# A change to a kernel

A Trainium2 kernel in raw Bass. Each change is traced through the code before it is run; then its result is given, and at the end why.

## The inputs

The reference program's inputs, by name, type and shape:

~~~text
x: float32 [2, 1024, 256]
ctx_768: float32 [2, 77, 192]
mask_BxS2_bf1: bool [2, 77]
g_xattn: float32 [2]
g_ffn: float32 [2]
L0_xattn_Wq: float32 [256, 256]
L0_xattn_bq: float32 [256]
L0_xattn_Wk: float32 [192, 256]
L0_xattn_bk: float32 [256]
L0_xattn_Wv: float32 [192, 256]
L0_xattn_bv: float32 [256]
L0_xattn_W1: float32 [256, 512]
L0_xattn_b1: float32 [512]
L0_xattn_W2: float32 [512, 256]
L0_xattn_b2: float32 [256]
L0_ffn_w_gate: float32 [704, 256]
L0_ffn_w_up: float32 [704, 256]
L0_ffn_w_down: float32 [256, 704]
L1_xattn_Wq: float32 [256, 256]
L1_xattn_Wk: float32 [192, 256]
L1_xattn_Wv: float32 [192, 256]
L1_xattn_Wo: float32 [256, 256]
L1_ffn_gate: float32 [256, 8]
L1_ffn_W1: float32 [8, 256, 512]
L1_ffn_b1: float32 [8, 512]
L1_ffn_W2: float32 [8, 512, 256]
L1_ffn_b2: float32 [8, 256]
~~~

## The kernel

This version passes the check below. Parts that the changes do not touch are left out, as marked.

~~~python
from contextlib import ExitStack
import concourse.bass as bass
from concourse import mybir
ALU = mybir.AluOpType
ACT = mybir.ActivationFunctionType
AX = mybir.AxisListType
F32 = mybir.dt.float32
F32R = mybir.dt.float32r
F16 = mybir.dt.float16
BF16 = mybir.dt.bfloat16
I32 = mybir.dt.int32
U8 = mybir.dt.uint8
P = 128
B, N, D = 2, 1024, 256
M, CTX = 77, 192
HEADS = 16
HD = D // HEADS
TOK = B * N
TILES = TOK // P
# ... lines 20 to 22 left out
KD = D // P
KC, CP = 2, CTX // 2
HM = HEADS * M
HPB = 4
SB = HPB * M
NB = HEADS // HPB
PT = -(-HM // P)
HMP = PT * P
PB = 8
HH = HEADS // 2
LOW = 32
SLOT = HD + 1
HID = 512
FH = HID // P
# ... lines 37 to 42 left out
EXPERTS = 8
# ... lines 44 to 55 stand in the diff
WHOLE = 1.5 * 2.0 ** 23
TIES_DOWN = 1.0 - 2.0 ** -22
CREDIT = 4
HEAD0 = [P * j // M for j in range(PT)]
ROWS = [min(P, HM - P * j) for j in range(PT)]
NHEAD = [(P * j + ROWS[j] - 1) // M - HEAD0[j] + 1 for j in range(PT)]
NH_MAX = max(NHEAD)
class Chain:
    def __init__(self, eng, sem):
        self.eng, self.sem, self.origin, self.n = eng, sem, 0, 0
    def done(self, ins):
        ins.then_inc(self.sem, 1)
        self.n += 1
        return self.origin + self.n
    def wait(self, value):
        self.eng.wait_ge(self.sem, value)
    def link(self, ins):
        self.wait(self.done(ins))
    def loop(self, i, per):
        self.before = self.origin + self.n
# ... lines 76 to 79 left out
def wait(eng, sem, count):
    if isinstance(count, int) and count <= 0:
        return
    eng.wait_ge(sem, count + CREDIT)
def bcast(ap, dim, n):
    a = ap.unsqueeze(dim)
    return a.broadcast_to([n if d == dim else s for d, s in enumerate(a.shape)])
def build(nc, I, out):
    with ExitStack() as ctx:
        def sb(name, shape, dt, stack=ctx):
            return stack.enter_context(nc.sbuf_tensor(name, shape, dt))
        def sem(name):
            return ctx.enter_context(nc.semaphore(name))
        def sems(prefix, names):
            return {n: sem(f"{prefix}_{n}") for n in names.split()}
        ps = ctx.enter_context(nc.psum_tensor("ps", [P, 8, 512], F32))
        x_sb = sb("x_sb", [P, TILES, D], F32)
        ident = sb("ident", [P, P], F32)
# ... lines 98 to 100 left out
        gates = sb("gates", [P, 4], F32)
# ... lines 102 to 106 left out
        shift1 = sb("shift1", [P, TILES], F32)
# ... lines 108 to 116 stand in the diff
        aT_lo = sb("aT_lo", [P, KD, TOK], F32R, att)
        wq_hi = sb("wq_hi", [P, 2, KD, D], F32R, att)
# ... lines 119 to 125 left out
        bq_col = sb("bq_col", [P, KD], F32, att)
# ... lines 127 to 134 stand in the diff
        ctxT = sb("ctxT", [CP, KC, B * M], F32, prep)
# ... lines 136 to 140 left out
        spread = sb("spread", [M, HM], BF16, prep)
# ... lines 142 to 157 left out
        work = ExitStack()
        prob = sb("prob", [P, HM], F32, work)
# ... lines 160 to 167 stand in the diff
        q_hi = sb("q_hi", [P, KD, 2 * P], F32R, work)
# ... lines 169 to 205 left out
        fhT_lo = sb("fhT_lo", [P, 2, len(FI), P], F32R, ffn)
# ... lines 207 to 232 stand in the diff
        eb1_now = sb("eb1_now", [P, 2, FH], F32, moe)
        eh = sb("eh", [P, 2, HID], F32, moe)
# ... lines 235 to 260 stand in the diff
                return
            eng.wait_ge(att_s[name], count + n * PER[name] + CREDIT)
        ln = [sem(f"moments{n}") for n in range(4)]
        rs = [sem(f"rstd{n}") for n in range(4)]
# ... lines 265 to 271 stand in the diff
            eng.drain().then_inc(bar, 1)
            eng.wait_ge(bar, 5 * n)
        def credits(eng, names):
            for s in names:
                eng.sem_inc(s, CREDIT)
# ... lines 277 to 281 left out
        def two_parts(ap):
            return ap.bitcast(F32)
        def spread_keys(eng, n, hf, b, hi):
            if hi:
                src, dst = two_parts(kT_hi[:, n, hf, b * M:(b + 1) * M]), kbd_hi
            else:
                src, dst = kT_lo[:, n, hf, b * M:(b + 1) * M], kbd_lo
# ... lines 289 to 303 left out
        def _(sp):
# ... lines 305 to 320 left out
            sp.dma_start(bq_col[:, :], I["L0_xattn_bq_cols"]).then_inc(ld["q"], 16)
            for c in range(4):
                sp.dma_start(x_sb[:, 4 * c:4 * c + 4], xt[:, 4 * c:4 * c + 4]).then_inc(ld[f"x{c}"], 16)
            sp.dma_start(gates[:, 0:2], I["g_xattn"].rearrange("(a n) -> a n", a=1).broadcast_to([P, 2])).then_inc(ld["bias"], 16)
# ... lines 325 to 333 stand in the diff
            sp.dma_start(b2_row[:, :], I["L0_xattn_b2"].rearrange("(a n) -> a n", a=1).broadcast_to([P, D])).then_inc(ld["w2"], 16)
# ... lines 335 to 337 left out
            for n, name in enumerate(("w_gate", "w_up")):
# ... lines 339 to 341 left out
                sp.dma_start(w4[0:INTER - whole, n, W4 - D:], w[whole:]).then_inc(ld["gu"] if n == 0 else ld["up"], 16)
            sp.dma_start(w4[:, 2, 0:2 * INTER].rearrange("p (g k) -> p g k", g=2),
                         I["L0_ffn_w_down"].rearrange("(g p) k -> p g k", p=P)).then_inc(ld["d"], 16)
            barrier(sp, 4)
# ... lines 346 to 373 stand in the diff
                sp.dma_start(ot[:, t], x_sb[:, t]).then_inc(stored, 16)
            sp.wait_ge(stored, 16 * TILES)
# ... lines 376 to 382 stand in the diff
                ch.link(dve.tensor_copy(hi, src))
                return dve.tensor_tensor(lo, src, two_parts(hi), ALU.subtract)
# ... lines 385 to 457 left out
            def attention(n):
# ... lines 459 to 469 left out
                    dve.tensor_tensor(xT_lo[:, :, :], src, two_parts(xT_hi[:, :, :]), ALU.subtract).then_inc(s["xlo"], 1)
                def q_low(p):
                    att_wait(dve, n, "qhi", p + 1)
                    src = ps[:, 7].rearrange("p (k n) -> p k n", k=KD)
                    if n == 0:
                        for k in range(KD):
                            ins = dve.scalar_tensor_tensor(out=q_lo[:, k], in0=src[:, k], scalar=bq_col[:, k:k + 1],
                                                           in1=two_parts(q_hi[:, k]), op0=ALU.add, op1=ALU.subtract)
# ... lines 478 to 496 stand in the diff
                    o = ps[:, 6, 0:HEADS * SLOT].rearrange("p (h d) -> p h d", d=SLOT)
                    ch.link(dve.reciprocal(rsum[:, :], o[:, :, HD]))
                    dve.tensor_tensor(attn[:, :].rearrange("p (h d) -> p h d", d=HD), o[:, :, 0:HD],
                                      bcast(rsum[:, :], 2, HD), ALU.mult).then_inc(s["norm"], 1)
                def o_low(t):
                    att_wait(dve, n, "othi", t + 1)
                    src = ps[:, 6, 0:D].rearrange("p (k n) -> p k n", k=KD)
                    if n == 0:
                        dst, hi = aT_lo[:, :, bass.ds(t * P, P)], aT_hi[:, :, bass.ds(t * P, P)]
                    else:
                        dst, hi = oT_lo[:, :, :], oT_hi[:, :, :]
                    dve.tensor_tensor(dst, src, two_parts(hi), ALU.subtract).then_inc(s["otlo"], 1)
                def residual(t):
                    att_wait(dve, n, "wo", t + 1)
                    dve.scalar_tensor_tensor(out=x_sb[:, t], in0=ps[:, 6, 0:D], scalar=tanh_g[:, 1:2],
# ... lines 512 to 524 stand in the diff
                        q_low(query)
                    if pair is not None:
                        normalise(pair)
                    if back and n:
                        residual(t - 2)
                    if pair is not None:
                        x_low(pair)
# ... lines 532 to 538 stand in the diff
                normalise(0)
                x_low(0)
# ... lines 541 to 547 stand in the diff
                    step(2 * i + 3, query=i + 2)
# ... lines 549 to 574 left out
                    dve.tensor_tensor(x_sb[:, t], x_sb[:, t], upd[:, k], ALU.add).then_inc(ml["res"], 1)
# ... lines 576 to 616 left out
                dve.tensor_tensor(lo, src, two_parts(hi), ALU.subtract).then_inc(fw["lo"], 1)
# ... lines 618 to 668 left out
            for t in range(TILES):
                dve.tensor_scalar(rn[:, t], x_sb[:, t], mv[:, 3, t, 0:1], rstd[:, 3, t:t + 1], ALU.subtract,
# ... lines 671 to 677 stand in the diff
            dve.tensor_copy(E3(logits), ps[:, 6, 0:TILES * EXPERTS].rearrange("p (t e) -> p t e", e=EXPERTS)).then_inc(rt["logits_out"], 1)
            dve.wait_ge(rt["logits_out"], 1)
            top, arg = ls[0], ls[1]
            pick, first, rest, prob_e, second, place = lw[0], lw[1], lw[2], lw[3], lw[5], lw[6]
            ch.link(dve.tensor_reduce(top[:, :], E3(logits), AX.X, ALU.max))
            dve.tensor_tensor(E3(lw[4]), E3(logits), wide(top), ALU.subtract).then_inc(rt["gates"], 1)
# ... lines 684 to 693 left out
            dve.tensor_tensor(both[:, 0:TILES], E3(first), E3(second), ALU.add).then_inc(rt["both"], 1)
            dve.wait_ge(rt["rank"], 1)
            dve.wait_ge(rt["const"], 1)
            need, end, begin = (tiles_of[:, n] for n in range(3))
# ... lines 698 to 703 left out
            ranks = ps[:, 7, 0:TILES * EXPERTS].rearrange("p (t e) -> p t e", e=EXPERTS)
# ... lines 705 to 717 stand in the diff
            ch.link(dve.tensor_tensor(E3(prob_e), E3(prob_e), wide(ls[3]), ALU.mult))
# ... lines 719 to 723 left out
            ch.link(dve.tensor_scalar(ls[2][:, :], ls[2][:, :], 1e-12, None, ALU.max))
# ... lines 725 to 737 stand in the diff
                dve.tensor_tensor(xeT_lo[:, j % 2], src, two_parts(xeT_hi[:, j % 2]), ALU.subtract).then_inc(mo["xlo"], 1)
            def h_split(j):
# ... lines 740 to 742 left out
                flat = lambda a: a[:, j % 2].rearrange("p f n -> p (f n)")
# ... lines 744 to 755 stand in the diff
                    h_split(j - 1)
                if j + 1 < SLOTS:
# ... lines 758 to 769 stand in the diff
                ins.then_inc(mo["acc"], 1)
# ... lines 771 to 785 stand in the diff
            def inverse_deviation(n, part=1, first=0, last=TILES):
# ... lines 787 to 804 left out
                    pool.tensor_tensor(p_lo[:, c], prob[:, c], p_hi[:, c], ALU.subtract).then_inc(s["lo"], 1)
# ... lines 806 to 854 left out
                low_parts(1, t)
# ... lines 856 to 891 stand in the diff
            credits(act, [ml["relu"]])
            credits(act, [fs_[n] for n in "xnorm xhi xlo silu hthi htlo".split()])
            act.wait_ge(ld["v"], 64)
            act.activation(spread[:, :], stage[0:M, 2:5, :].rearrange("p a n -> p (a n)")[:, 0:HM], ACT.Copy)\
                .then_inc(kp["spread"], 1)
            act.wait_ge(ld["q"], 64)
# ... lines 898 to 906 stand in the diff
            act.wait_ge(kp["zero"], 1)
            for g in range(B):
                for j in range(PT):
# ... lines 910 to 913 left out
                    dst = vbd[0:r, 1, g, j, :, 0:nh * SLOT].rearrange("p c (s d) -> p c s d", s=nh)
# ... lines 915 to 918 left out
            def attention(n):
# ... lines 920 to 934 left out
                def exp(t, h):
                    if h == 0:
                        att_wait(act, n, "lo", 2 * t)
# ... lines 938 to 946 stand in the diff
                    c = (0, PB, 2 * PB, 2 * PT)
                    dst = pT[:, c[g]:c[g + 1]].rearrange("p j n -> p (j n)").bitcast(F32)
                    act.activation(dst, ps[:, 4 + g % 2, 0:(c[g + 1] - c[g]) * P // 2], ACT.Copy).then_inc(s["pev"], 1)
                def o_high(t):
                    att_wait(act, n, "ot", t + 1)
                    src = ps[:, 6, 0:D].rearrange("p (k n) -> p k n", k=KD)
                    if n == 0:
                        dst = aT_hi[:, :, bass.ds(t * P, P)]
                    else:
                        att_wait(act, n, "wo", t)
                        dst = oT_hi[:, :, :]
                    act.activation(dst, src, ACT.Copy).then_inc(s["othi"], 1)
                def step(t, pair=None, front=True, mid=True, back=True):
                    if mid:
                        p_out(t - 1, 0)
                    if back:
                        o_high(t - 2)
                    if mid:
                        p_out(t - 1, 1)
                    if front:
                        exp(t, 0)
                    if mid:
                        p_out(t - 1, 2)
                    if front:
                        exp(t, 1)
                    if pair is not None:
                        x_high(pair)
                        q_high(pair)
# ... lines 975 to 1066 left out
            f_hidden(15, 1)
# ... lines 1068 to 1074 stand in the diff
                    act.wait_ge(rt["logit"], t - RB + 1)
# ... lines 1076 to 1094 stand in the diff
                if j >= 2:
                    act.wait_ge(mo["up"], j - 1)
# ... lines 1097 to 1114 left out
            for j in range(SLOTS + 1):
# ... lines 1116 to 1119 left out
                if j + 1 < SLOTS:
# ... lines 1121 to 1127 stand in the diff
                pe.matmul(out, l_hi, r_hi, start=start, stop=False)
                pe.matmul(out, l_hi, r_lo, start=False, stop=False)
                return pe.matmul(out, l_lo, r_hi, start=False, stop=stop)
# ... lines 1131 to 1163 left out
            def attention(n):
# ... lines 1165 to 1180 left out
                    ins.then_inc(s["q"], 1)
# ... lines 1182 to 1189 stand in the diff
                        ins = three(ps[:, bank, 0:SB], q_hi[:, h, c], q_lo[:, h, c], rhs[0], rhs[1], True, n == 0)
# ... lines 1191 to 1206 stand in the diff
                        att_wait(pe, n, "pev", 3 * t)
# ... lines 1208 to 1218 left out
                def values(t):
# ... lines 1220 to 1224 left out
                    for j in range(PT):
                        w = NHEAD[j] * SLOT
                        o = ps[:, 6, HEAD0[j] * SLOT:HEAD0[j] * SLOT + w]
                        hi, lo = (j, PB + j) if j < PB else (PB + j, PB + j + PT - PB)
# ... lines 1229 to 1232 left out
                def o_transpose(t):
# ... lines 1234 to 1236 left out
                    ins.then_inc(s["ot"], 1)
                def project(t):
                    att_wait(pe, n, "otlo", t + 1)
# ... lines 1240 to 1261 stand in the diff
                        x_transpose(pair)
                    if more:
                        scores(t + 1, 1 - col, 0)
                    if mid:
                        values(t - 1)
                    if more:
                        scores(t + 1, 1 - col, 1)
                    if pair is not None:
                        query(pair)
# ... lines 1271 to 1276 left out
                for t in range(2, 14, 2):
                    step(t, 0, pair=t // 2 + 1)
# ... lines 1279 to 1286 stand in the diff
                wait(pe, ml["relu"], 2 * (c - 1))
# ... lines 1288 to 1440 left out
            for t in range(TILES):
                rest = TILES - t
# ... lines 1443 to 1448 stand in the diff
                if j >= 2:
                    pe.wait_ge(mo["xlo"], j - 1)
# ... lines 1451 to 1465 stand in the diff
                if j >= 2:
# ... lines 1467 to 1470 left out
            def e_down(j, e):
                pe.wait_ge(mo["split"], j + 1)
# ... lines 1473 to 1479 stand in the diff
                if j < SLOTS:
# ... lines 1481 to 1498 left out
    ctx = _np.asarray(inputs['ctx_768'])
# ... lines 1500 to 1524 left out
~~~

## The check

Each version is built for the chip and then run in the instruction-level simulator with its race detector on. The run must end, and the outputs must be finite and agree with the reference within bounds. A version can fail by a data race, a semaphore race, a deadlock, NaN or inf, wrong values, a read of memory that it has not written, or a refusal by the build. The simulator fills memory that was never written with NaN and refuses most reads of bytes that still belong to an earlier tile.

## Change 1, to the kernel above

~~~diff
--- before.py
+++ after.py
@@ -44,12 +44,13 @@
 TOPK = 2
 RB = 4
 SLOTS = (TOPK * TOK + EXPERTS * (P - 1)) // P
-RING = 4
+RING = 6
+AHEAD = 4
+YRING = 4
 GROUP = 2
 GROUPS = TILES // GROUP
-GSLOT = GROUP * TOPK
-GRING = TILES // GSLOT
-ZEROED = 16 * 13
+PICKS = TOPK * TILES
+POOL_LOW = 2
 EPS = 1e-5
 BIG = 3.3895313892515355e38
 MAGIC = 1.5 * 2.0 ** 22
@@ -108,9 +109,11 @@
         scratch = sb("scratch", [P, 1], F32)
         tri = sb("tri", [P, P], BF16)
         ones_b = sb("ones_b", [P, P], BF16)
-        tile_no = sb("tile_no", [1, SLOTS], F32)
-        count_i = sb("count_i", [1, SLOTS], I32)
-        zeros = sb("zeros", [P, 4 * D], F32)
+        count_i = sb("count_i", [P, P], I32)
+        count = sb("count", [P, P], F32)
+        row_i = sb("row_i", [P, 2], I32)
+        row_no = sb("row_no", [P, 2], F32)
+        pick_no = sb("pick_no", [P, PICKS], F32)
         unit = sb("unit", [P, EXPERTS], F32)
         att = ExitStack()
         aT_hi = sb("aT_hi", [P, KD, TOK], F32R, att)
@@ -127,8 +130,6 @@
         mask_row = sb("mask_row", [P, B, SB], BF16, att)
         one_row = sb("one_row", [P, P], BF16, att)
         ident_h = sb("ident_h", [P, P], F16, att)
-        ident_b = sb("ident_b", [P, P], BF16, att)
-        head_sel = sb("head_sel", [LOW + HH, HM // 2], BF16, att)
         prep = ExitStack()
         stage = sb("stage", [P, 6, 512], F32, prep)
         stage_sel = sb("stage_sel", [LOW + HH, HM // 2], F32, prep)
@@ -160,8 +161,6 @@
         p_hi = sb("p_hi", [P, HMP], F16, work)
         p_lo = sb("p_lo", [P, HMP], F16, work)
         pT = sb("pT", [P, 2 * PT, P], F16, work)
-        nmax = sb("nmax", [P, 2, P], BF16, work)
-        nmaxT = sb("nmaxT", [LOW + HH, 2, P], BF16, work)
         xn = sb("xn", [P, 2, D], F32, work)
         xT_hi = sb("xT_hi", [P, KD, 2 * P], F32R, work)
         xT_lo = sb("xT_lo", [P, KD, 2 * P], F32R, work)
@@ -207,26 +206,37 @@
         ffn.close()
         att.close()
         moe = ExitStack()
-        w1h = [sb(f"w1h{k}", [P, EXPERTS, HID], F32R, moe) for k in range(KD)]
-        w1l = [sb(f"w1l{k}", [P, EXPERTS, HID], F32R, moe) for k in range(KD)]
-        w2h = [sb(f"w2h{f}", [P, EXPERTS, D], F32R, moe) for f in range(FH)]
-        w2l = [sb(f"w2l{f}", [P, EXPERTS, D], F32R, moe) for f in range(FH)]
+        eh_w = sb("eh_w", [P, EXPERTS, KD + FH // 2, HID], F32R, moe)
+        el_w = sb("el_w", [P, EXPERTS, KD + FH // 2, HID], F32R, moe)
         rn = sb("rn", [P, TILES, D], F32, moe)
         eb1 = sb("eb1", [P, EXPERTS, FH], F32, moe)
         eb2 = sb("eb2", [P, EXPERTS, D], F32, moe)
-        idx = sb("idx", [P, TILES, TOPK], I32, moe)
+        src_row = sb("src_row", [P, SLOTS], I32, moe)
+        dst_row = sb("dst_row", [P, SLOTS], I32, moe)
         gw = sb("gw", [P, TOPK, TILES], F32, moe)
         meta = sb("meta", [1, SLOTS], I32, moe)
         wg_e = sb("wg_e", [P, KD, EXPERTS], F32, moe)
-        rT = zeros[:, :].rearrange("p (r k n) -> p r k n", r=RB, k=KD)
         logits = sb("logits", [P, TILES, EXPERTS], F32, moe)
         lw = [sb(f"lw{n}", [P, TILES, EXPERTS], F32, moe) for n in range(7)]
         ls = [sb(f"ls{n}", [P, TILES], F32, moe) for n in range(4)]
         both = sb("both", [P, TILES + 1, EXPERTS], BF16, moe)
         tiles_of = sb("tiles_of", [P, 3, EXPERTS], F32, moe)
-        over = sb("over", [1, SLOTS, EXPERTS], F32, moe)
-        at_tile = sb("at_tile", [1, SLOTS], F32, moe)
         rank = sb("rank", [P, EXPERTS], F32, moe)
+        slot = sb("slot", [P, TOPK, TILES], F32, moe)
+        in_tile = sb("in_tile", [P, TOPK, TILES], F32, moe)
+        at_row = sb("at_row", [P, TOPK, TILES], F32, moe)
+        route = ExitStack()
+        rT = sb("rT", [P, RB, KD, P], F32, route)
+        is_tile = sb("is_tile", [P, PICKS, SLOTS], BF16, route)
+        is_row = sb("is_row", [P, PICKS, P], BF16, route)
+        token = sb("token", [P, PICKS, 2, SLOTS], BF16, route)
+        pick_id = sb("pick_id", [P, SLOTS], F32, route)
+        pick_k = sb("pick_k", [P, SLOTS], F32, route)
+        pick_pad = sb("pick_pad", [P, SLOTS], F32, route)
+        pick_src = sb("pick_src", [P, SLOTS], F32, route)
+        over = sb("over", [1, SLOTS, EXPERTS], F32, route)
+        at_tile = sb("at_tile", [1, SLOTS], F32, route)
+        route.close()
         xin = sb("xin", [P, RING, D], F32, moe)
         xeT_hi = sb("xeT_hi", [P, 2, KD, P], F32R, moe)
         xeT_lo = sb("xeT_lo", [P, 2, KD, P], F32R, moe)
@@ -235,26 +245,27 @@
         ehid = sb("ehid", [P, 2, FH, P], F32, moe)
         ehT_hi = sb("ehT_hi", [P, 2, FH, P], F32R, moe)
         ehT_lo = sb("ehT_lo", [P, 2, FH, P], F32R, moe)
-        ey = rn[:, 0:RING]
+        ey = rn[:, 0:YRING]
+        yb = eh_w[:, 0:2 * TOPK].bitcast(F32).rearrange("p (k a) b n -> p k (a b n)", k=TOPK).rearrange("p k (t n) -> p k t n", n=D)
         moe.close()
-        xg = nc.dram_tensor("xg_rows", [SLOTS * P, D], F32).ap()
-        yg = nc.dram_tensor("yg_rows", [SLOTS * P, D], F32).ap()
+        x_rows = nc.dram_tensor("x_rows", [TOK, D], F32).ap()
+        y_rows = nc.dram_tensor("y_rows", [TOPK * TOK + P, D], F32).ap()
         ld = {n: sem(f"ld_{n}") for n in
-              "const x0 x1 x2 x3 ctx k v q w1 w2 bias gu up d wg moe".split()}
+              "const x0 x1 x2 x3 ctx k v q w1 w2 bias gu up d wg rank eb".split()}
         stored = sem("stored")
         ld_e = [sem(f"ld_e{e}") for e in range(EXPERTS)]
-        zeroed, scattered = sem("zeroed"), sem("scattered")
+        rows_out = sem("rows_out")
         xin_at = [sem(f"xin{n}") for n in range(RING)]
-        y_out = [sem(f"y_out{n}") for n in range(RING)]
+        y_out = [sem(f"y_out{n}") for n in range(YRING)]
         got = [sem(f"got{g}") for g in range(GROUPS)]
         bar = sem("bar")
         dve_done, pool_done, act_done = sem("dve_done"), sem("pool_done"), sem("act_done")
         kp = sems("kp", "k_ready k_used kT_ready v_ready b_ready b_used v3_ready c_ready c_used zero spread")
         tanh_ready = sem("tanh_ready")
-        ATT_NAMES = ("xn xt xhi xlo q qhi qlo scores nmax nt nT shifted exp hi lo pt pev pv norm ot othi otlo wo res")
+        ATT_NAMES = ("xn xt xhi xlo q qhi qlo scores shifted exp hi lo pt pev pv norm ot othi otlo wo res")
         att_s = sems("a", ATT_NAMES)
         PER = dict(dict.fromkeys("xn xt xhi xlo q qhi qlo".split(), PAIRS), **dict.fromkeys("pv norm ot othi otlo".split(), TILES),
-                   **dict.fromkeys("scores nmax nt nT shifted exp hi lo".split(), 2 * TILES),
+                   **dict.fromkeys("scores shifted exp hi lo".split(), 2 * TILES),
                    **dict.fromkeys("pt pev".split(), 3 * TILES), **dict.fromkeys("wo res".split(), 0))
         def att_wait(eng, n, name, count):
             if isinstance(count, int) and count <= 0:
@@ -265,7 +276,7 @@
         ml = sems("m", "weights up relu split down res")
         fw = sems("fw", "zero scaled quant quant_down wt hi lo")
         fs_ = sems("f", "xnorm xscaled xq xt xhi xl xlo gate gu silu prod scaled hq ht hthi hl htlo down res")
-        rt = sems("r", "const zero xn xt full logit logits_out gates prob both rank slots meta")
+        rt = sems("r", "const xn xt full logit logits_out gates prob both rank spread picked rows meta")
         mo = sems("e", "hi weights low xt xhi xlo up h ht bias relu split down y acc")
         block = ctx.enter_context(nc.Block())
         def barrier(eng, n):
@@ -325,9 +336,6 @@
             sp.dma_start(gates[:, 2:4], I["g_ffn"].rearrange("(a n) -> a n", a=1).broadcast_to([P, 2])).then_inc(ld["bias"], 16)
             sp.dma_start(mask_u8[:, :], I["mask"].rearrange("b m -> (b m)").rearrange("(a n) -> a n", a=1)).then_inc(ld["bias"], 16)
             barrier(sp, 1)
-            sp.wait_ge(rt["zero"], 1)
-            for c in range(SLOTS // 3):
-                sp.dma_start(xg[3 * c * P:3 * (c + 1) * P].rearrange("(p a) d -> p (a d)", p=P), zeros[:, 0:3 * D]).then_inc(zeroed, 16)
             sp.dma_start(stage1[:, 0].rearrange("p (k n) -> p k n", k=KD), I["L0_xattn_W1"].rearrange("(k p) n -> p k n", p=P)).then_inc(ld["w1"], 16)
             sp.dma_start(b1_col[:, :], I["L0_xattn_b1_cols"]).then_inc(ld["w1"], 16)
             sp.dma_start(stage1[:, 1].rearrange("p (k n) -> p k n", k=FH), I["L0_xattn_W2"].rearrange("(k p) n -> p k n", p=P)).then_inc(ld["w2"], 16)
@@ -346,28 +354,28 @@
             barrier(sp, 5)
             barrier(sp, 6)
             sp.dma_start(wg_e[:, :, :], I["L1_ffn_gate"].rearrange("(k p) e -> p k e", p=P)).then_inc(ld["wg"], 16)
-            sp.dma_start(rank[:, :], I["c_rank"]).then_inc(ld["moe"], 16)
-            w1v = I["L1_ffn_W1"].rearrange("e (k p) n -> p e k n", p=P)
-            w2v = I["L1_ffn_W2"].rearrange("e (f p) n -> p e f n", p=P)
-            for e in range(EXPERTS):
-                for k in range(KD):
-                    sp.dma_start(w1l[k][:, e].bitcast(F32), w1v[:, e, k]).then_inc(ld_e[e], 16)
-                for f in range(FH):
-                    sp.dma_start(w2l[f][:, e].bitcast(F32), w2v[:, e, f]).then_inc(ld_e[e], 16)
-            sp.dma_start(eb1[:, :, :], I["L1_ffn_b1_cols"].rearrange("p (e f) -> p e f", f=FH)).then_inc(ld["moe"], 16)
-            sp.dma_start(eb2[:, :, :], I["L1_ffn_b2"].rearrange("(a e) n -> a e n", a=1).broadcast_to([P, EXPERTS, D])).then_inc(ld["moe"], 16)
-            def load_tile(j):
-                if j >= RING:
-                    sp.wait_ge(mo["xt"], j - RING + 1)
-                sp.dma_start(xin[:, j % RING], xg[j * P:(j + 1) * P]).then_inc(xin_at[j % RING], 16)
-            sp.wait_ge(scattered, 16 * TOPK * TILES)
-            for j in range(RING - 1):
-                load_tile(j)
-            for j in range(SLOTS):
-                if j + RING - 1 < SLOTS:
-                    load_tile(j + RING - 1)
-                sp.wait_ge(mo["y"], j + 1)
-                sp.dma_start(yg[j * P:(j + 1) * P], ey[:, j % RING]).then_inc(y_out[j % RING], 16)
+            sp.dma_start(rank[:, :], I["c_rank"]).then_inc(ld["rank"], 16)
+            sp.dma_start(eb1[:, :, :], I["L1_ffn_b1_cols"].rearrange("p (e f) -> p e f", f=FH)).then_inc(ld["eb"], 16)
+            def load_expert(e):
+                sp.dma_start(el_w[:, e, 0:KD].bitcast(F32), I["L1_ffn_W1"][e].rearrange("(k p) n -> p k n", p=P)).then_inc(ld_e[e], 16)
+                sp.dma_start(el_w[:, e, KD:].rearrange("p a (b n) -> p (a b) n", n=D).bitcast(F32),
+                             I["L1_ffn_W2"][e].rearrange("(f p) n -> p f n", p=P)).then_inc(ld_e[e], 16)
+            load_expert(0)
+            load_expert(1)
+            xr = x_rows.rearrange("(t p) d -> p t d", p=P)
+            for c in range(4):
+                sp.wait_ge(rt["xn"], 4 * c + 4)
+                sp.dma_start(xr[:, 4 * c:4 * c + 4], rn[:, 4 * c:4 * c + 4]).then_inc(rows_out, 16)
+            load_expert(2)
+            sp.dma_start(eb2[:, :, :], I["L1_ffn_b2"].rearrange("(a e) n -> a e n", a=1).broadcast_to([P, EXPERTS, D])).then_inc(ld["eb"], 16)
+            for e in range(3, EXPERTS):
+                load_expert(e)
+            for n in range(YRING):
+                sp.wait_ge(y_out[n], 16 * len(range(n, SLOTS, YRING)))
+            yr = y_rows[0:TOPK * TOK].rearrange("(k t p) d -> p k t d", p=P, k=TOPK)
+            for g in range(GROUPS):
+                for k in range(TOPK):
+                    sp.dma_start(yb[:, k, GROUP * g:GROUP * (g + 1)], yr[:, k, GROUP * g:GROUP * (g + 1)]).then_inc(got[g], 16)
             ot = out.rearrange("b (t p) d -> p (b t) d", p=P)
             for t in range(TILES):
                 sp.wait_ge(mo["acc"], t + 1)
@@ -376,7 +384,7 @@
         @block.vector
         def _(dve):
             ch = Chain(dve, dve_done)
-            credits(dve, [att_s[n] for n in "xn xlo qlo nmax nT norm otlo res".split()])
+            credits(dve, [att_s[n] for n in "xn xlo qlo shifted norm otlo res".split()])
             credits(dve, [ml["split"], ml["res"]])
             credits(dve, [fs_[n] for n in "xscaled prod scaled res".split()])
             def split(hi, lo, src):
@@ -478,19 +486,18 @@
                     else:
                         ins = dve.tensor_tensor(q_lo[:, :, :], src, two_parts(q_hi[:, :, :]), ALU.subtract)
                     ins.then_inc(s["qlo"], 1)
-                def maxima(t, h):
+                def softmax_shift(t, h):
                     att_wait(dve, n, "scores", 2 * t + h + 1)
                     sc = ps[:, 2 * h:2 * h + 2, 0:SB].rearrange("p b (h m) -> p b h m", m=M)
                     top = smax[:, HH * h:HH * (h + 1)]
                     ch.link(dve.tensor_reduce(top.rearrange("p (b h) -> p b h", h=HPB), sc, AX.X, ALU.max))
-                    att_wait(dve, n, "nt", 2 * (t - 1) + h + 1)
-                    ch.link(dve.tensor_scalar(nmax[:, h, 0:HH], top, -1.0, None, ALU.mult))
-                    dve.scalar_tensor_tensor(out=nmax[:, h, LOW:LOW + HH], in0=top, scalar=-1.0, in1=nmax[:, h, 0:HH],
-                                             op0=ALU.mult, op1=ALU.subtract).then_inc(s["nmax"], 1)
-                def max_out(t, h):
-                    att_wait(dve, n, "nt", 2 * t + h + 1)
-                    att_wait(dve, n, "shifted", 2 * (t - 1) + h + 1)
-                    dve.tensor_copy(nmaxT[:, h], ps[0:LOW + HH, 2 * h, SB:SB + P]).then_inc(s["nT"], 1)
+                    att_wait(dve, n, "lo", 2 * (t - 1) + h + 1)
+                    dst = prob[:, h * HM // 2:(h + 1) * HM // 2]
+                    for k in range(2):
+                        one = slice(k * SB, (k + 1) * SB)
+                        ins = dve.tensor_tensor(dst[:, one].rearrange("p (h m) -> p h m", m=M), sc[:, k],
+                                                bcast(top[:, k * HPB:(k + 1) * HPB], 2, M), ALU.subtract)
+                    ins.then_inc(s["shifted"], 1)
                 def norm(t):
                     att_wait(dve, n, "pv", t + 1)
                     att_wait(dve, n, "ot", t)
@@ -512,13 +519,11 @@
                                              in1=x_sb[:, t], op0=ALU.mult, op1=ALU.add).then_inc(s["res"], 1)
                 def step(t, pair=None, query=None, back=True, front=True):
                     if front:
-                        maxima(t, 0)
+                        softmax_shift(t, 0)
                     if back:
                         norm(t - 2)
                     if front:
-                        maxima(t, 1)
-                        max_out(t, 0)
-                        max_out(t, 1)
+                        softmax_shift(t, 1)
                     if back:
                         o_low(t - 2)
                     if query is not None:
@@ -532,7 +537,6 @@
                     if back and n:
                         att_wait(dve, n, "res", t - 1)
                         moments(t - 2)
-                ch.done(dve.memset(nmax[:, :, :], 0.0))
                 ch.done(dve.memset(p_hi[:, HM:], 0.0))
                 ch.link(dve.memset(p_lo[:, HM:], 0.0))
                 dve.wait_ge(rs[2 * n], 1 + n)
@@ -541,7 +545,7 @@
                 q_low(0)
                 step(0, pair=1, back=False)
                 step(1, query=1, back=False)
-                per = 10 + 2 * n
+                per = 6 + 2 * n
                 with dve.Fori(0, 6) as i:
                     ch.loop(i, per)
                     step(2 * i + 2, pair=i + 2)
@@ -671,7 +675,7 @@
                                   ALU.mult).then_inc(rt["xn"], 1)
             ch.done(dve.memset(both[:, TILES], 0.0))
             dve.wait_ge(rt["logit"], TILES)
-            dve.wait_ge(ld["moe"], 48)
+            dve.wait_ge(ld["rank"], 16)
             E3 = lambda a: a[:, :, :]
             wide = lambda a: bcast(a[:, :], 2, EXPERTS)
             rk = bcast(rank[:, :], 1, TILES)
@@ -705,13 +709,33 @@
             ch.link(dve.tensor_tensor(E3(place), ranks, bcast(begin, 1, TILES), ALU.add))
             ch.done(dve.tensor_tensor(E3(pick), E3(place), E3(first), ALU.mult))
             ch.link(dve.tensor_tensor(E3(rest), E3(place), E3(second), ALU.mult))
-            ch.done(dve.tensor_reduce(ls[2][:, :], E3(pick), AX.X, ALU.add))
-            ch.link(dve.tensor_reduce(ls[3][:, :], E3(rest), AX.X, ALU.add))
-            ch.link(dve.tensor_copy(idx[:, :, 0], ls[2][:, :]))
-            dve.tensor_copy(idx[:, :, 1], ls[3][:, :]).then_inc(rt["slots"], 1)
-            ch.link(dve.tensor_tensor(over[:, :, :], bcast(end[0:1], 1, SLOTS), bcast(tile_no[:, :], 2, EXPERTS), ALU.is_le))
+            ch.done(dve.tensor_reduce(slot[:, 0], E3(pick), AX.X, ALU.add))
+            ch.link(dve.tensor_reduce(slot[:, 1], E3(rest), AX.X, ALU.add))
+            ch.link(dve.tensor_scalar(in_tile[:, :, :], slot[:, :, :], 1.0 / P, 0.5 / P - 0.5, ALU.mult, ALU.add))
+            ch.link(dve.tensor_scalar(in_tile[:, :, :], in_tile[:, :, :], WHOLE, None, ALU.add))
+            ch.link(dve.tensor_scalar(in_tile[:, :, :], in_tile[:, :, :], WHOLE, None, ALU.subtract))
+            ch.done(dve.scalar_tensor_tensor(out=at_row[:, :, :], in0=in_tile[:, :, :], scalar=-float(P), in1=slot[:, :, :],
+                                             op0=ALU.mult, op1=ALU.add))
+            tile_no = count[:, 0:SLOTS]
+            picks = lambda a: a[:, :, :].rearrange("p k t -> p (k t)")
+            ch.link(dve.tensor_tensor(is_tile[:, :, :], bcast(picks(in_tile), 2, SLOTS), bcast(tile_no, 1, PICKS), ALU.is_equal))
+            dve.tensor_scalar(token[:, :, 0], is_tile[:, :, :], row_no[:, 0:1], None, ALU.mult)
+            dve.tensor_tensor(token[:, :, 1], is_tile[:, :, :], bcast(pick_no[:, :], 2, SLOTS), ALU.mult)
+            for k in range(TOPK):
+                dve.tensor_tensor(is_row[:, k * TILES:(k + 1) * TILES], bcast(at_row[:, k], 2, P), bcast(count[:, :], 1, TILES),
+                                  ALU.is_equal).then_inc(rt["spread"], 1)
+            ch.link(dve.tensor_tensor(over[:, :, :], bcast(end[0:1], 1, SLOTS), bcast(count[0:1, 0:SLOTS], 2, EXPERTS), ALU.is_le))
             ch.link(dve.tensor_reduce(at_tile[:, :], over[:, :, :], AX.X, ALU.add))
             dve.tensor_scalar(meta[:, :], at_tile[:, :], EXPERTS - 1.0, None, ALU.min).then_inc(rt["meta"], 1)
+            dve.wait_ge(rt["picked"], 1)
+            row_of, pick_of = ps[:, 5, 0:SLOTS], ps[:, 5, SLOTS:2 * SLOTS]
+            ch.done(dve.tensor_scalar(pick_id[:, :], pick_of, float(P), -float(P), ALU.mult, ALU.add))
+            ch.done(dve.tensor_scalar(pick_k[:, :], pick_of, TILES + 0.5, float(TOK), ALU.is_ge, ALU.mult))
+            ch.link(dve.tensor_scalar(pick_pad[:, :], pick_of, 0.5, row_no[:, 1:2], ALU.is_lt, ALU.mult))
+            ch.link(dve.tensor_tensor(pick_id[:, :], pick_id[:, :], row_of, ALU.add))
+            ch.link(dve.tensor_tensor(pick_src[:, :], pick_id[:, :], pick_k[:, :], ALU.subtract))
+            dve.tensor_scalar(src_row[:, :], pick_src[:, :], 0.0, None, ALU.max).then_inc(rt["rows"], 1)
+            dve.tensor_tensor(dst_row[:, :], pick_id[:, :], pick_pad[:, :], ALU.add).then_inc(rt["rows"], 1)
             dve.wait_ge(rt["prob"], 1)
             ch.link(dve.tensor_reduce(ls[2][:, :], E3(prob_e), AX.X, ALU.add))
             ch.link(dve.reciprocal(ls[3][:, :], ls[2][:, :]))
@@ -725,13 +749,11 @@
             ch.link(dve.reciprocal(ls[3][:, :], ls[2][:, :]))
             ch.link(dve.tensor_scalar(ls[3][:, :], ls[3][:, :], tanh_g[:, 3:4], None, ALU.mult))
             ch.link(dve.tensor_tensor(gw[:, :, :], gw[:, :, :], bcast(ls[3][:, :], 1, TOPK), ALU.mult))
-            for e in range(EXPERTS // 2, EXPERTS):
+            def weights_low(e):
                 dve.wait_ge(mo["hi"], e + 1)
-                for k in range(KD):
-                    dve.tensor_tensor(w1l[k][:, e], two_parts(w1l[k][:, e]), two_parts(w1h[k][:, e]), ALU.subtract)
-                for f in range(FH):
-                    ins = dve.tensor_tensor(w2l[f][:, e], two_parts(w2l[f][:, e]), two_parts(w2h[f][:, e]), ALU.subtract)
-                ins.then_inc(mo["low"], 1)
+                if e == POOL_LOW:
+                    dve.wait_ge(mo["weights"], e)
+                dve.tensor_tensor(el_w[:, e], two_parts(el_w[:, e]), two_parts(eh_w[:, e]), ALU.subtract).then_inc(mo["weights"], 1)
             def x_low(j):
                 dve.wait_ge(mo["xhi"], j + 1)
                 src = ps[:, 6 + j % 2, 0:D].rearrange("p (k n) -> p k n", k=KD)
@@ -744,12 +766,13 @@
                 split(flat(ehT_hi), flat(ehT_lo), flat(ehid)).then_inc(mo["split"], 1)
             def y_out_tile(j):
                 dve.wait_ge(mo["down"], j + 1)
-                if j >= RING:
-                    dve.wait_ge(y_out[j % RING], 16 * (j // RING))
+                if j >= YRING:
+                    dve.wait_ge(y_out[j % YRING], 16 * (j // YRING))
                 e = dve.value_load(meta[0:1, j:j + 1], min_val=0, max_val=EXPERTS - 1)
-                dve.tensor_tensor(ey[:, j % RING], ps[:, 4 + j % 2, 0:D], eb2[:, bass.ds(e, 1)].rearrange("p a n -> p (a n)"),
+                dve.tensor_tensor(ey[:, j % YRING], ps[:, 4 + j % 2, 0:D], eb2[:, bass.ds(e, 1)].rearrange("p a n -> p (a n)"),
                                   ALU.add).then_inc(mo["y"], 1)
             dve.wait_ge(rt["meta"], 1)
+            dve.wait_ge(ld["eb"], 32)
             x_low(0)
             for j in range(SLOTS + 2):
                 if 1 <= j <= SLOTS:
@@ -758,12 +781,13 @@
                     x_low(j + 1)
                 if j >= 2:
                     y_out_tile(j - 2)
+                if j + POOL_LOW < EXPERTS:
+                    weights_low(j + POOL_LOW)
             for t in range(TILES):
                 g = t // GROUP
-                dve.wait_ge(got[g], 16 * GSLOT)
+                dve.wait_ge(got[g], 16 * TOPK)
                 for k in range(TOPK):
-                    at = (g % GRING) * GSLOT + (t % GROUP) * TOPK + k
-                    ins = dve.scalar_tensor_tensor(out=x_sb[:, t], in0=rn[:, at], scalar=gw[:, k, t:t + 1],
+                    ins = dve.scalar_tensor_tensor(out=x_sb[:, t], in0=yb[:, k, t], scalar=gw[:, k, t:t + 1],
                                                    in1=x_sb[:, t], op0=ALU.mult, op1=ALU.add)
                     if k == 0:
                         ch.link(ins)
@@ -771,15 +795,17 @@
         @block.gpsimd
         def _(pool):
             credits(pool, [att_s["lo"]])
-            credits(pool, [fs_["xq"], fs_["hq"], mo["weights"]])
+            credits(pool, [fs_["xq"], fs_["hq"]])
             ch = Chain(pool, pool_done)
             pool.memset(vbd_flat[:, :].bitcast(F32), 0.0)\
                 .then_inc(kp["zero"], 1)
-            pool.memset(zeros[:, :], 0.0).then_inc(rt["zero"], 1)
             ch.done(pool.memset(ones_b[:, :], 1.0))
             ch.done(pool.memset(unit[:, :], 1.0))
-            ch.link(pool.iota(count_i[:, :], [[1, SLOTS]], base=0, channel_multiplier=0))
-            ch.done(pool.tensor_copy(tile_no[:, :], count_i[:, :]))
+            ch.done(pool.iota(count_i[:, :], [[1, P]], base=0, channel_multiplier=0))
+            ch.link(pool.iota(row_i[:, :], [[TOPK * TOK + P, 2]], base=0, channel_multiplier=1))
+            ch.done(pool.tensor_copy(count[:, :], count_i[:, :]))
+            ch.link(pool.tensor_copy(row_no[:, :], row_i[:, :]))
+            ch.done(pool.tensor_scalar(pick_no[:, :], count[:, 0:PICKS], 1.0, None, ALU.add))
             ch.link(pool.affine_select(tri[:, :], ones_b[:, :], [[1, P]], ALU.is_gt, 0.0, base=0, channel_multiplier=-1))
             pool.sem_inc(rt["const"], 1)
             pool.wait_ge(dve_done, 6)
@@ -856,36 +882,23 @@
             inverse_deviation(3, 1, last=EARLY)
             inverse_deviation(3, 2, first=EARLY)
             barrier(pool, 6)
-            def expert_low(e):
+            for e in range(POOL_LOW):
                 pool.wait_ge(mo["hi"], e + 1)
-                for k in range(KD):
-                    pool.tensor_tensor(w1l[k][:, e], two_parts(w1l[k][:, e]), two_parts(w1h[k][:, e]), ALU.subtract)
-                for f in range(FH):
-                    ins = pool.tensor_tensor(w2l[f][:, e], two_parts(w2l[f][:, e]), two_parts(w2h[f][:, e]), ALU.subtract)
-                ins.then_inc(mo["weights"], 1)
-            for e in range(EXPERTS // 2):
-                expert_low(e)
-            pool.wait_ge(rt["slots"], 1)
-            pool.wait_ge(rt["xn"], TILES)
-            pool.wait_ge(zeroed, ZEROED)
-            for t in range(TILES):
-                for k in range(TOPK):
-                    pool.indirect_dma_start(xg, bass.IndirectOffsetOnAxis(ap=idx[:, t, k:k + 1], axis=0), rn[:, t], None)\
-                        .then_inc(scattered, 16)
-            wait(pool, mo["weights"], EXPERTS // 2)
-            for e in range(EXPERTS // 2):
-                pool.wait_ge(mo["low"], e + 1)
-                pool.sem_inc(mo["weights"], 1)
-            for n in range(RING):
-                pool.wait_ge(y_out[n], 16 * len(range(n, SLOTS, RING)))
-            for t in range(TILES):
-                g = t // GROUP
-                if t % GROUP == 0 and g >= GRING:
-                    pool.wait_ge(mo["acc"], (g - GRING + 1) * GROUP)
-                for k in range(TOPK):
-                    at = (g % GRING) * GSLOT + (t % GROUP) * TOPK + k
-                    pool.indirect_dma_start(rn[:, at], None, yg, bass.IndirectOffsetOnAxis(ap=idx[:, t, k:k + 1], axis=0))\
-                        .then_inc(got[g], 16)
+                pool.tensor_tensor(el_w[:, e], two_parts(el_w[:, e]), two_parts(eh_w[:, e]), ALU.subtract).then_inc(mo["weights"], 1)
+            def gather(j):
+                if j >= RING:
+                    pool.wait_ge(mo["xt"], j - RING + 1)
+                pool.indirect_dma_start(xin[:, j % RING], None, x_rows, bass.IndirectOffsetOnAxis(ap=src_row[:, j:j + 1], axis=0))                    .then_inc(xin_at[j % RING], 16)
+            def scatter(j):
+                pool.wait_ge(mo["y"], j + 1)
+                pool.indirect_dma_start(y_rows, bass.IndirectOffsetOnAxis(ap=dst_row[:, j:j + 1], axis=0), ey[:, j % YRING], None)                    .then_inc(y_out[j % YRING], 16)
+            pool.wait_ge(rows_out, 64)
+            pool.wait_ge(rt["rows"], 2)
+            for j in range(SLOTS + AHEAD):
+                if j < SLOTS:
+                    gather(j)
+                if j >= AHEAD:
+                    scatter(j - AHEAD)
         @block.scalar
         def _(act):
             credits(act, [att_s[n] for n in "xhi qhi exp hi pev othi".split()])
@@ -898,9 +911,7 @@
             for hi, _, at in splits:
                 act.activation(hi, stage[:, at], ACT.Copy).then_inc(act_done, 1)
             act.wait_ge(ld["const"], 64)
-            act.activation(head_sel[:, :], stage_sel[:, :], ACT.Copy)
             act.activation(ident_h[:, :], ident[:, :], ACT.Copy)
-            act.activation(ident_b[:, :], ident[:, :], ACT.Copy)
             act.activation(neg_ident[:, :], ident[:, :], ACT.Copy, scale=-1.0)
             act.wait_ge(ld["bias"], 48)
             act.activation(tanh_g[:, :], gates[:, :], ACT.Tanh).then_inc(tanh_ready, 1)
@@ -938,9 +949,8 @@
                         att_wait(act, n, "pt", 3 * t)
                     att_wait(act, n, "shifted", 2 * t + h + 1)
                     c = slice(h * HM // 2, (h + 1) * HM // 2)
-                    for dst, name in ((prob, "exp"), (p_hi, "hi")):
-                        act.activation(dst[:, c].rearrange("p (b n) -> p b n", b=2), ps[:, 2 * h:2 * h + 2, 0:SB], ACT.Exp)\
-                            .then_inc(s[name], 1)
+                    act.activation(p_hi[:, c], prob[:, c], ACT.Exp).then_inc(s["hi"], 1)
+                    act.activation(prob[:, c], prob[:, c], ACT.Exp).then_inc(s["exp"], 1)
                 def p_out(t, g):
                     att_wait(act, n, "pt", 3 * t + g + 1)
                     att_wait(act, n, "pv", t)
@@ -1068,7 +1078,6 @@
             barrier(act, 5)
             attention(1)
             barrier(act, 6)
-            act.wait_ge(zeroed, ZEROED)
             for t in range(TILES):
                 act.wait_ge(rt["xt"], t + 1)
                 if t >= RB:
@@ -1076,19 +1085,15 @@
                 src = ps[:, t % RB, 0:D].rearrange("p (k n) -> p k n", k=KD)
                 act.activation(rT[:, t % RB], src, ACT.Copy).then_inc(rt["full"], 1)
             def expert_high(e):
-                act.wait_ge(ld_e[e], 16 * (KD + FH))
-                for k in range(KD):
-                    act.activation(w1h[k][:, e], two_parts(w1l[k][:, e]), ACT.Copy)
-                for f in range(FH):
-                    ins = act.activation(w2h[f][:, e], two_parts(w2l[f][:, e]), ACT.Copy)
-                ins.then_inc(mo["hi"], 1)
-            for e in range(EXPERTS // 4):
+                act.wait_ge(ld_e[e], 32)
+                act.activation(eh_w[:, e], two_parts(el_w[:, e]), ACT.Copy).then_inc(mo["hi"], 1)
+            for e in range(POOL_LOW):
                 expert_high(e)
             act.wait_ge(rt["gates"], 1)
             act.activation(lw[3][:, :, :], lw[4][:, :, :], ACT.Exp).then_inc(rt["prob"], 1)
-            for e in range(EXPERTS // 4, EXPERTS):
+            for e in range(POOL_LOW, EXPERTS):
                 expert_high(e)
-            act.wait_ge(ld["moe"], 48)
+            act.wait_ge(ld["eb"], 32)
             act.wait_ge(rt["meta"], 1)
             def x_high(j):
                 act.wait_ge(mo["xt"], j + 1)
@@ -1121,7 +1126,7 @@
                     x_high(j + 1)
         @block.tensor
         def _(pe):
-            credits(pe, [att_s[n] for n in "xt q scores nt shifted pt pv ot wo".split()])
+            credits(pe, [att_s[n] for n in "xt q scores pt pv ot wo".split()])
             credits(pe, [ml["up"], ml["down"]])
             credits(pe, [fs_[n] for n in "xt xl gate gu ht hl down".split()])
             def three(out, l_hi, l_lo, r_hi, r_lo, start, stop):
@@ -1182,8 +1187,7 @@
                 def scores(t, col, h):
                     b = t // TPB
                     att_wait(pe, n, "qlo", t // 2 + 1)
-                    att_wait(pe, n, "exp", 2 * (t - 1) + h + 1)
-                    att_wait(pe, n, "hi", 2 * (t - 1) + h + 1)
+                    att_wait(pe, n, "shifted", 2 * (t - 1) + h + 1)
                     c = slice(col * P, (col + 1) * P)
                     for bank in range(2 * h, 2 * h + 2):
                         rhs = [k[:, n, b, bank * SB:(bank + 1) * SB] for k in (kbd_hi, kbd_lo)]
@@ -1191,16 +1195,6 @@
                         if n == 1:
                             ins = pe.matmul(ps[:, bank, 0:SB], one_row[:, :], mask_row[:, b], start=False, stop=True)
                     ins.then_inc(s["scores"], 1)
-                def max_transpose(t, h):
-                    att_wait(pe, n, "nmax", 2 * t + h + 1)
-                    pe.matmul(ps[:, 2 * h, SB:SB + P], nmax[:, h], ident_b[:, :], start=False, stop=True,
-                              skip_group_check=True).then_inc(s["nt"], 1)
-                def shift(t, h):
-                    att_wait(pe, n, "nT", 2 * t + h + 1)
-                    for k in range(2):
-                        ins = pe.matmul(ps[:, 2 * h + k, 0:SB], nmaxT[:, h], head_sel[:, k * SB:(k + 1) * SB],
-                                        start=False, stop=True, skip_group_check=True)
-                    ins.then_inc(s["shifted"], 1)
                 def p_transpose(t, g):
                     if g == 0:
                         att_wait(pe, n, "hi", 2 * t + 2)
@@ -1240,22 +1234,14 @@
                     for k in range(KD):
                         ins = three(ps[:, 6, 0:D], oT_hi[:, k], oT_lo[:, k], wo_hi[:, k], wo_lo[:, k], k == 0, k == KD - 1)
                     ins.then_inc(s["wo"], 1)
-                def step(t, col, pair=None, back=True, front=True, mid=True, more=True):
+                def step(t, col, pair=None, back=True, mid=True, more=True):
                     if mid:
                         p_transpose(t - 1, 0)
-                    if front:
-                        max_transpose(t, 0)
                     if back:
                         o_transpose(t - 2)
                     if mid:
                         p_transpose(t - 1, 1)
-                    if front:
-                        max_transpose(t, 1)
-                        shift(t, 0)
-                    if mid:
                         p_transpose(t - 1, 2)
-                    if front:
-                        shift(t, 1)
                     if back and n:
                         project(t - 2)
                     if pair is not None:
@@ -1279,8 +1265,8 @@
                     step(t + 1, 1)
                 step(14, 0)
                 step(15, 1, more=False)
-                step(16, 0, front=False, more=False)
-                step(17, 1, front=False, mid=False, more=False)
+                step(16, 0, more=False)
+                step(17, 1, mid=False, more=False)
             attention(0)
             barrier(pe, 2)
             def up(c, par):
@@ -1443,6 +1429,11 @@
                 o = ps[:, 7, (t + 1) * EXPERTS:(TILES + 1) * EXPERTS].rearrange("p (t e) -> p t e", e=EXPERTS)
                 ins = pe.matmul(o, ones_b[:, :], bcast(both[:, t], 1, rest), start=False, stop=True, skip_group_check=True)
             ins.then_inc(rt["rank"], 1)
+            for k in range(TOPK):
+                pe.wait_ge(rt["spread"], k + 1)
+                for i in range(k * TILES, (k + 1) * TILES):
+                    ins = pe.matmul(ps[:, 5, 0:2 * SLOTS], is_row[:, i], token[:, i].rearrange("p a n -> p (a n)"), start=(i == 0), stop=(i == PICKS - 1))
+            ins.then_inc(rt["picked"], 1)
             pe.wait_ge(rt["meta"], 1)
             def x_transpose(j):
                 pe.wait_ge(xin_at[j % RING], 16 * (j // RING + 1))
@@ -1451,15 +1442,17 @@
                 for k in range(KD):
                     ins = pe.transpose(ps[:, 6 + j % 2, k * P:(k + 1) * P], xin[:, j % RING, k * P:(k + 1) * P], ident[:, :])
                 ins.then_inc(mo["xt"], 1)
-            def moving(w, e):
-                return w[:, bass.ds(e, 1)].rearrange("p a n -> p (a n)")
+            def up_w(w, e, k):
+                return w[:, bass.ds(e, 1), k].rearrange("p a n -> p (a n)")
+            def down_w(w, e, f):
+                return w[:, bass.ds(e, 1), KD + f // 2, (f % 2) * D:(f % 2 + 1) * D].rearrange("p a n -> p (a n)")
             def e_up(j, e):
-                pe.wait_ge(mo["weights"], e + 1 + CREDIT)
+                pe.wait_ge(mo["weights"], e + 1)
                 pe.wait_ge(mo["xlo"], j + 1)
                 if j >= 2:
                     pe.wait_ge(mo["h"], j - 1)
                 for k in range(KD):
-                    ins = three(ps[:, j % 2], xeT_hi[:, j % 2, k], xeT_lo[:, j % 2, k], moving(w1h[k], e), moving(w1l[k], e), k == 0, k == KD - 1)
+                    ins = three(ps[:, j % 2], xeT_hi[:, j % 2, k], xeT_lo[:, j % 2, k], up_w(eh_w, e, k), up_w(el_w, e, k), k == 0, k == KD - 1)
                 ins.then_inc(mo["up"], 1)
             def h_transpose(j):
                 pe.wait_ge(mo["h"], j + 1)
@@ -1473,7 +1466,7 @@
                 if j >= 2:
                     pe.wait_ge(mo["y"], j - 1)
                 for f in range(FH):
-                    ins = three(ps[:, 4 + j % 2, 0:D], ehT_hi[:, j % 2, f], ehT_lo[:, j % 2, f], moving(w2h[f], e), moving(w2l[f], e), f == 0, f == FH - 1)
+                    ins = three(ps[:, 4 + j % 2, 0:D], ehT_hi[:, j % 2, f], ehT_lo[:, j % 2, f], down_w(eh_w, e, f), down_w(el_w, e, f), f == 0, f == FH - 1)
                 ins.then_inc(mo["down"], 1)
             x_transpose(0)
             for j in range(SLOTS + 2):
~~~

### Trace

1. Hunks in order.
- Constants: `RING = 6`, `AHEAD = 4`, `YRING = 4`, `PICKS` = 32, `POOL_LOW = 2`. `GSLOT`, `GRING`, `ZEROED` go.
- Early SBUF: `zeros`, `tile_no` go; `count_i` becomes [P, P]; `count`, `row_i`, `row_no`, `pick_no` come. `head_sel`, `ident_b`, `nmax`, `nmaxT` go.
- Expert buffers: `eh_w`, `el_w` [P,8,4,512]; `src_row`, `dst_row`, `slot`, `in_tile`, `at_row`; a `route` stack closed before `xin`; `yb` over `eh_w`.
- DRAM `x_rows`, `y_rows`; semaphores `ld_rank`, `ld_eb`, `rows_out`, `spread`, `picked`, `rows`.
- SP: zeroing removed, `load_expert`, row stores, linear reload into `yb`.
- DVE: `softmax_shift`; slot-to-row inversion; `weights_low`.
- Pool: iotas, two experts' low parts, gather/scatter loop.
- ACT: Exp from `prob`, order hi then exp. PE: max transposes removed, inversion matmuls into bank 5, new weight views.

2. Softmax hand-off, t=0, 1 and 15. `softmax_shift(t, h)` waits `scores` 2t+h+1, reduces into `smax`, links, waits `lo` 2(t-1)+h+1, and writes half h of `prob`. At t=0 the count is not positive; at t=15, h=1 it is 30 plus the offsets. ACT waits `shifted` 2t+h+1, writes `p_hi` from `prob`, then overwrites `prob`. Can DVE overwrite `prob` while ACT reads it? The `lo` wait stands behind Pool's `p_lo` subtraction, which consumes both ACT results. Pool's own waits (lines 787 to 804) are left out, so its response to the swapped `hi`/`exp` order cannot be read; nothing printed contradicts it.

3. PE `scores(t+1, h)` now waits `shifted` 2t+h+1. DVE is the only reader of banks 2h and 2h+1, and its increment sits on the second subtraction, so both banks have been read. The operands are one PSUM tensor plus an SBUF broadcast, and the output is SBUF: legal on VectorE.

4. Is there a cycle? PE step t needs ACT/Pool results of t-1, then `norm(t-2)`, then `shifted(t)`. DVE at t needs `scores(t)`, issued in PE step t-1, and `lo(t-1)`. ACT's `exp(t,0)` needs `pt` 3t, which is PE `p_transpose(t-1, 2)`, now issued before the scores. No edge points back. Links per two steps: two from `softmax_shift` plus one reciprocal, times two, equals 6, matching `per = 6 + 2 * n`. Credits moved with the producer: `shifted` to DVE; `nt` and `nmax` are gone.

5. Pool constants. `ch.link(pool.iota(row_i...))` waits for four increments, including `count_i`; the copies follow and link; `pick_no` is counted before the linked `affine_select`. `rt["const"]` rises afterwards, and DVE waits on it before using them. `row_no` holds p and 4224+p.

6. Inversion arithmetic. SLOTS = 5112//128 = 39. With slot 128q+r, `in_tile` starts as q+(r+0.5)/128-0.5, within 0.5 of q, so WHOLE rounds it to q; `at_row` = r. `token` values are at most 127 and 32, exact in bf16. `is_row` as stationary gives [row, 78 columns] in bank 5, within 512 columns. Each entry receives at most one pick.
   A used entry: `pick_id` = 128(pick-1)+p, which is 2048k+128t+p; subtracting 2048 for pick ≥ 17 gives the source. An empty entry: -128+4224+p = 4096+p, below 4224; its source is clamped to 0. All indices are in bounds.

7. Ordering around the matmuls. `is_tile` is linked before `token`; `at_row` is counted before that link. `spread` sits on later DVE instructions than `token`, and the Trainium skill's VectorE page has a next operation start only after the pipe empties. Bank 5 is read after `picked`; expert use of bank 5 needs DVE's later `split`. Bank sharing closes there.

8. Overlap of `route` with later buffers. `rT` takes bytes 0–4095, `is_tile` to 6591, `is_row` to 14783, `token` to 19775. `xin` takes 0–6143. Could a gather land while these are in use? Pool waits `rt["rows"]` 2, after `picked`, itself after every `rT`, `is_row` and `token` read on PE and every `is_tile` read on DVE. `xeT_*` follows `mo["xt"]`, hence the gather. `eb1_now` falls within `is_row`; its writer is left out, though the printed ACT work follows `x_high`. `over` and `at_tile` are consumed before `meta`.

9. Space: `eh_w` and `el_w` are 65536 B each, the same as the former expert tiles. `xin` gains 2048 B, `zeros` returns 4096 B, and routing scratch lies under later buffers. Growth is not positive.

10. Weights. ACT waits `ld_e[e]` 32, two DMAs. Pool raises `mo["weights"]` to 1 and 2; DVE at e=2 waits for 2 before raising to 3, so the producers are ordered. `e_up` drops CREDIT just as Pool drops the credit. At DVE trip j the level before `h_split(j-1)` is j+2, enough while tile j's expert is at most j+1; empty experts alone would break this, improbable with 4096 picks. W2 chunk f sits at `KD + f // 2`, half f%2, in both load and `down_w`.

11. Expert loop. `gather(6)` waits `xt` 1; `gather(38)` waits 33, so each `xin_at` has one DMA in flight. `scatter(m)` follows `gather(m+4)`. DVE's `y_out_tile(m)` comes after `x_low(m+3)`, already gathered. `y_out[j % 4]` is awaited before reuse of `ey`. No stall appears.

12. DRAM. `x_rows`: SP stores after `xn` 4, 8, 12, 16; Pool waits 64. `y_rows`: do two scatters touch one row? Real picks are unique, but padding of consecutive tiles goes to 4096+p, and `scatter(j)` waits only for y, which orders it after `scatter(j-4)`. So padding writes of neighbouring tiles are truly unordered; the Trainium skill's DMA page says completion order is not given by the queue. The rows are never read: `yr` takes `y_rows[0:TOPK * TOK]`. Whether the detector compares runtime rows of two scatters on one queue is not shown. The earlier `xg` scatters were also unordered, but on distinct rows, so they do not settle it.

13. `yb` reuses experts 0–3 of `eh_w`: 2×16×256 floats = 8192, exact. SP waits every `y_out`, which stands after the last `e_down` on PE, the DVE low parts, and Pool's reads through the `weights` wait. `got[g]` reaches 32, and DVE waits 32. `ey` over `rn` follows `rows_out`.

14. Weighing: values, bounds, waits and space close. The one concrete doubt is unordered padding writes to rows nobody reads, possible only if the detector resolves indirect rows; next is Pool's unseen wait after the hi/exp swap. Both would be data races. The riskiest new access, gathers into `xin` over the routing scratch, is closed by `pool.wait_ge(rt["rows"], 2)`. The forecast is a pass, with a data race as the main alternative.

Verdict before the run: it passes the check (chance of passing: 66 in 100).

### Result

The version failed with a data race.

~~~text
RaceCondition: Single-core race (core 0)
WRITE(y_rows) without proper synchronization with prior op WRITE(y_rows) that updates y_out0 to 160, but this WRITE only waited on y_out0 >= 144. Both are SDMA packets (numbered per (queue, engine) ring, over the whole run, in the order their producers registered them): prior is packet #75 on SWDGE queue 0 (qPoolDynamic) engine 8; current is packet #76 on SWDGE queue 0 (qPoolDynamic) engine 8: same ring (engine 8), but no packet from #75 up to (not including) #76 carries DMB or WB, and a bit on the later packet itself orders nothing before it. Remedy: DMB or WB on the earlier packet (or one be [cut]
Prior Instruction I-3262 :  PL DMACopy out=[dt.float32@y_rows_set:[[256, 4224], [1, 256]]] in=[dt.float32@rn_set:[[4096, 128], [1, 256]], dt.int32@dst_row_set+36:[[39, 128], [1, 1]], R[Pool_last_index_3260]] queue=qPoolDynamic mode=Copy oob_is_err=True cce_op=AluOpType.bypass single_packet=False ant_dge_precooked=False  update:S[y_out0]+=16
Current Instruction I-3266 :  PL DMACopy out=[dt.float32@y_rows_set:[[256, 4224], [1, 256]]] in=[dt.float32@rn_set+256:[[4096, 128], [1, 256]], dt.int32@dst_row_set+37:[[39, 128], [1, 1]], R[Pool_last_index_3264]] queue=qPoolDynamic mode=Copy oob_is_err=True cce_op=AluOpType.bypass single_packet=False ant_dge_precooked=False  update:S[y_out1]+=16
~~~

## Trying a fix

Step 12 found it: I-3262 is scatter(36), raising y_out0 to 160, and I-3266 is scatter(37). On y_out0, I-3266 is ordered only behind y_out0 >= 144, scatter(32). Their padding shares rows 4096+p. Distinct padding rows per tile cure this without serializing scatters. The message's remedy is cut.

~~~diff
--- before.py
+++ after.py
@@ -250,5 +250,5 @@
         moe.close()
         x_rows = nc.dram_tensor("x_rows", [TOK, D], F32).ap()
-        y_rows = nc.dram_tensor("y_rows", [TOPK * TOK + P, D], F32).ap()
+        y_rows = nc.dram_tensor("y_rows", [TOPK * TOK + SLOTS * P, D], F32).ap()
         ld = {n: sem(f"ld_{n}") for n in
               "const x0 x1 x2 x3 ctx k v q w1 w2 bias gu up d wg rank eb".split()}
@@ -728,9 +728,11 @@
             ch.link(dve.tensor_reduce(at_tile[:, :], over[:, :, :], AX.X, ALU.add))
             dve.tensor_scalar(meta[:, :], at_tile[:, :], EXPERTS - 1.0, None, ALU.min).then_inc(rt["meta"], 1)
+            ch.link(dve.tensor_scalar(pick_pad[:, :], tile_no, float(P), row_no[:, 1:2], ALU.mult, ALU.add))
             dve.wait_ge(rt["picked"], 1)
             row_of, pick_of = ps[:, 5, 0:SLOTS], ps[:, 5, SLOTS:2 * SLOTS]
             ch.done(dve.tensor_scalar(pick_id[:, :], pick_of, float(P), -float(P), ALU.mult, ALU.add))
             ch.done(dve.tensor_scalar(pick_k[:, :], pick_of, TILES + 0.5, float(TOK), ALU.is_ge, ALU.mult))
-            ch.link(dve.tensor_scalar(pick_pad[:, :], pick_of, 0.5, row_no[:, 1:2], ALU.is_lt, ALU.mult))
+            ch.link(dve.scalar_tensor_tensor(out=pick_pad[:, :], in0=pick_of, scalar=0.5, in1=pick_pad[:, :],
+                                             op0=ALU.is_lt, op1=ALU.mult))
             ch.link(dve.tensor_tensor(pick_id[:, :], pick_id[:, :], row_of, ALU.add))
             ch.link(dve.tensor_tensor(pick_src[:, :], pick_id[:, :], pick_k[:, :], ALU.subtract))
~~~

An empty entry of tile j now goes to row 4096+128j+p, at most 9087 of 9088, so no two scatters share a row. The first 4096 rows and the source clamp stay as they were. SBUF does not grow; the in-place step reads one PSUM operand and follows a link. The extra link raises dve_done by one, a small risk if a left-out line counts it. A fault after the scatters could still show. Chance of passing: 87 in 100.

The patched version passed the check.

The pass confirms that distinct padding rows remove this race. The patch cures it with no added order between scatters: `y_rows` grows by 4,864 rows, and DVE does one more linked operation. It gives up no overlap of the scatters and no part of the change, and the printed code shows no second place with shared rows. The three edits ran together, so none is proven alone, and the patched version was not run on a chip.

## Why change 1 failed

Within one ring a later packet's write is not ordered after an earlier packet's write. The Trainium skill's DMA page likewise has the issuing engine wait on the first DMA's completion semaphore before it issues a dependent one, and Pool has no such wait between `scatter(36)` and `scatter(37)`. Before the change, `yg` took one separate block of rows per tile, so unordered stores never met.

On a chip (not run) the lost write would do no harm: `yr` takes only `y_rows[0:TOPK * TOK]`, so only the checker objects.

The trace in hindsight. Step 12 had the fault, yet left it open because the detector's handling of runtime rows on one queue "is not shown", and step 14 forecast a pass. That the rows are never read was also allowed to weigh against a failure. The check as stated fails a version by a data race and makes no exception for bytes that are never read. The arithmetic of step 6, with the missing wait between neighbouring scatters, was enough to make a data race the forecast.

Step 7 rests on a wrong use of the VectorE page. That page calls the pipe drain a start-to-start gap, not a data-visibility fence, so it does not show that `token` has landed when a later instruction raises `spread`. No race there was reported, and the patched version keeps those lines. The other doubt of step 14, Pool's wait after the hi/exp swap, is also untouched by the patch, and the patched version passes the check.

To carry over. When an indirect scatter sends unused entries to dummy rows, compute those rows for any two DMAs that can be in flight together. Where they share a row, find the semaphore wait that orders them, or give them distinct rows; rows that nobody reads still count as a race in this check.
